# GpSimd path that adds x and the base bias to the output tile: a per-tile marker write and its scratch column

A Trainium2 kernel in raw Bass, reviewed for correctness before it was run.

## The reference

~~~python
import numpy as np
import jax
import jax.numpy as jnp
def _softmax(x, axis=-1):
    return jax.nn.softmax(x, axis=axis)
def _gelu(x):
    return jax.nn.gelu(x, approximate=True)
def _silu(x):
    return jax.nn.silu(x)
def _sigmoid(x):
    return jax.nn.sigmoid(x)
def _layernorm(x, axis=-1, eps=1e-05):
    m = jnp.mean(x, axis=axis, keepdims=True)
    v = jnp.var(x, axis=axis, keepdims=True)
    return (x - m) / jnp.sqrt(v + eps)
def _scatter_add(tgt, idx, src, axis=0):
    return tgt.at[idx].add(src)
def _segment_sum(src, seg, n):
    return jax.ops.segment_sum(src, seg, n)
kernel_name = 'mk_adaln_ffn_d1_seqx_r4_35b4e8'
def setup_inputs(seed: int=0):
    np.random.seed(seed)
    _w = jnp.asarray
    def _rec_inputs():
        import jax
        import jax.numpy as jnp
        _rk = jax.random.key(seed)
        x = -0.000125 + 0.9999 * jax.random.normal(jax.random.fold_in(_rk, 1), (128, 64, 1024), jnp.float32)
        _lenS = 64 - jax.random.randint(jax.random.fold_in(_rk, 7), (128,), 0, max(1, 64 // 4) + 1, jnp.int32)
        _lenS2 = 64 - jax.random.randint(jax.random.fold_in(_rk, 8), (128,), 0, max(1, 64 // 4) + 1, jnp.int32)
        cond_128 = 0.0061147 + 1.02565 * jax.random.normal(jax.random.fold_in(_rk, 11), (128, 128), jnp.float32)
        return (x, cond_128)
    x, cond_128 = _rec_inputs()
    def _L0_cond_setup():
        import jax, jax.numpy as jnp
        import numpy as np
        K = 8
        T = 1.0
        D_EMBD = 128
        IN_C = 64
        OUT_C = 64
        BS = 32
        H = 1024
        HID = 128
        key = jax.random.key(seed)
        ks = jax.random.split(key, 10)
        s = lambda fan_in: 1.0 / np.sqrt(fan_in)
        return {'x': jax.random.normal(ks[0], (BS, IN_C, H), dtype=jnp.float32), 'embedding': jax.random.normal(ks[1], (BS, D_EMBD), dtype=jnp.float32), 'W0': jax.random.normal(ks[2], (D_EMBD, HID), dtype=jnp.float32) * s(D_EMBD), 'b0': jnp.zeros((HID,), dtype=jnp.float32), 'W1': jax.random.normal(ks[3], (HID, HID), dtype=jnp.float32) * s(HID), 'b1': jnp.zeros((HID,), dtype=jnp.float32), 'W2': jax.random.normal(ks[4], (HID, K), dtype=jnp.float32) * s(HID), 'b2': jnp.zeros((K,), dtype=jnp.float32), 'weight': jax.random.normal(ks[5], (K, OUT_C, IN_C, 1), dtype=jnp.float32) * s(IN_C), 'bias_k': jax.random.normal(ks[6], (K, OUT_C), dtype=jnp.float32) * 0.1}
    _L0_cond_all = _L0_cond_setup()
    _L0_cond_in = {k: v for k, v in _L0_cond_all.items() if k in ('W0', 'b0', 'W1', 'b1', 'W2', 'b2', 'weight', 'bias_k')}
    del _L0_cond_all
    def _L0_ffn_setup():
        import jax, jax.numpy as jnp
        import numpy as np
        R = 16
        NUM_EXPERTS = 8
        TOP_K = 2
        LORA_ALPHA = 32
        SCALING = LORA_ALPHA / R
        key = jax.random.key(seed)
        ks = jax.random.split(key, 6)
        d_in, d_out = (1024, 1024)
        x = jax.random.normal(ks[0], (4, 512, d_in), dtype=jnp.float32)
        W_base = jax.random.normal(ks[1], (d_out, d_in), dtype=jnp.float32) * 0.02
        b_base = jax.random.normal(ks[2], (d_out,), dtype=jnp.float32) * 0.02
        W_router = jax.random.normal(ks[3], (NUM_EXPERTS, d_in), dtype=jnp.float32) * 0.01
        A = jax.random.normal(ks[4], (NUM_EXPERTS, R, d_in), dtype=jnp.float32) * 0.02
        B = jax.random.normal(ks[5], (NUM_EXPERTS, d_out, R), dtype=jnp.float32) * 0.02
        return {'x': x, 'W_base': W_base, 'b_base': b_base, 'W_router': W_router, 'A': A, 'B': B}
    _L0_ffn_all = _L0_ffn_setup()
    _L0_ffn_in = {k: v for k, v in _L0_ffn_all.items() if k in ('W_base', 'b_base', 'W_router', 'A', 'B')}
    del _L0_ffn_all
    return {'x': x, 'cond_128': cond_128, 'L0_cond_W0': _L0_cond_in['W0'], 'L0_cond_b0': _L0_cond_in['b0'], 'L0_cond_W1': _L0_cond_in['W1'], 'L0_cond_b1': _L0_cond_in['b1'], 'L0_cond_W2': _L0_cond_in['W2'], 'L0_cond_b2': _L0_cond_in['b2'], 'L0_cond_weight': _L0_cond_in['weight'], 'L0_cond_bias_k': _L0_cond_in['bias_k'], 'L0_ffn_W_base': _L0_ffn_in['W_base'], 'L0_ffn_b_base': _L0_ffn_in['b_base'], 'L0_ffn_W_router': _L0_ffn_in['W_router'], 'L0_ffn_A': _L0_ffn_in['A'], 'L0_ffn_B': _L0_ffn_in['B']}
def reference(x, cond_128, L0_cond_W0, L0_cond_b0, L0_cond_W1, L0_cond_b1, L0_cond_W2, L0_cond_b2, L0_cond_weight, L0_cond_bias_k, L0_ffn_W_base, L0_ffn_b_base, L0_ffn_W_router, L0_ffn_A, L0_ffn_B):
    import jax
    import jax.numpy as jnp
    def _L0_cond_ref(x, embedding, W0, b0, W1, b1, W2, b2, weight, bias_k):
        import jax, jax.numpy as jnp
        import numpy as np
        K = 8
        T = 1.0
        D_EMBD = 128
        IN_C = 64
        OUT_C = 64
        BS = 32
        H = 1024
        HID = 128
        h = jax.nn.gelu(embedding @ W0 + b0, approximate=False)
        h = jax.nn.gelu(h @ W1 + b1, approximate=False)
        att = jax.nn.softmax((h @ W2 + b2) / T, axis=-1)
        agg_w = jnp.einsum('bk,koi->boi', att, weight[..., 0])
        agg_b = att @ bias_k
        out = jnp.einsum('boi,bih->boh', agg_w, x) + agg_b[:, :, None]
        return out
    def _L0_ffn_ref(x, W_base, b_base, W_router, A, B):
        import jax, jax.numpy as jnp
        import numpy as np
        R = 16
        NUM_EXPERTS = 8
        TOP_K = 2
        LORA_ALPHA = 32
        SCALING = LORA_ALPHA / R
        orig_shape = x.shape
        d_in = x.shape[-1]
        x_flat = x.reshape(-1, d_in)
        logits = x_flat @ W_router.T
        probs = jax.nn.softmax(logits, axis=-1)
        topk_probs, topk_idx = jax.lax.top_k(probs, TOP_K)
        topk_probs = topk_probs / jnp.sum(topk_probs, axis=-1, keepdims=True)
        onehot = jax.nn.one_hot(topk_idx, NUM_EXPERTS, dtype=x.dtype)
        combine = jnp.einsum('nk,nke->ne', topk_probs, onehot)
        h = jnp.einsum('nd,erd->ner', x_flat, A)
        hw = h * combine[:, :, None]
        expert_out = jnp.einsum('ner,eor->no', hw, B) * SCALING
        base_out = x_flat @ W_base.T + b_base
        out = base_out + expert_out
        return out.reshape(*orig_shape[:-1], W_base.shape[0])
    x = x + _L0_ffn_ref(_L0_cond_ref(x, cond_128, L0_cond_W0, L0_cond_b0, L0_cond_W1, L0_cond_b1, L0_cond_W2, L0_cond_b2, L0_cond_weight, L0_cond_bias_k), L0_ffn_W_base, L0_ffn_b_base, L0_ffn_W_router, L0_ffn_A, L0_ffn_B)
    return x
_drawn_inputs = setup_inputs
def setup_inputs(seed=0):
    import zlib
    import numpy as np
    out = dict(_drawn_inputs(seed))
    spreads = {'L0_cond_b0': (0.0, 0.778), 'L0_cond_b1': (0.0, 0.466), 'L0_cond_b2': (0.0, 0.446)}
    factors = {'L0_ffn_b_base': 2.874}
    for name, (base, spread) in spreads.items():
        noise = np.random.default_rng([zlib.crc32(name.encode()), seed]).standard_normal(out[name].shape)
        drawn = base * np.exp(spread * noise) if base else spread * noise
        out[name] = jnp.asarray(drawn.astype(out[name].dtype))
    for name, factor in factors.items():
        out[name] = (out[name] * factor).astype(out[name].dtype)
    return out
~~~

## The kernel before

This version passed the check below.

Parts that the change does not touch are left out, as marked.

~~~python
from contextlib import ExitStack
import numpy as np
import concourse.bass as bass
from concourse import mybir
ALU = mybir.AluOpType
ACT = mybir.ActivationFunctionType
F32 = mybir.dt.float32
F32R = mybir.dt.float32r
U32 = mybir.dt.uint32
AX_X = mybir.AxisListType.X
P = 128
BATCH, CH, D = 128, 64, 1024
HID = 128
KERNELS = 8
EXPERTS, RANK = 8, 16
ER = EXPERTS * RANK
PAIR = P // CH
TILES = BATCH // PAIR
UNITS = TILES // 2
BANK = 512
AR = ER + EXPERTS
WIDE = AR + D
HALF = WIDE // 2
PART = HALF // 2
CHUNKS = 4
XBLOCK = CHUNKS * P
WBLOCK = CHUNKS * HALF
CUTS = (0, 384, 772, WIDE)
PIECES = 3
LORA_SCALE = 2.0
ROUTE_STEPS = 9
B11, B21, T1, B22, T2, T3, T4 = range(7)
PRODUCTS = 7
AT = {"A11": 1, "A12": 2, "S2": 3, "S1": 4, "S3": 5, "S4": 6, "A22": 7}
FIRST_AT = {"A11": 1, "A12": 2, "S1": 3, "S4": 4, "S2": 5, "S3": 6, "A22": 7}
WEIGHT = {"A11": B11, "A12": B21, "S2": T2, "S1": T1, "S3": T3, "S4": B22, "A22": T4}
LAST_AT = {"A11": 1, "A12": 2, "S2": 3, "S1": 4, "S4": 5, "S3": 6, "A22": 7}
SLOT = {"A11": 0, "A12": 1, "S2": 2, "S1": 3, "S3": 0, "S4": 1, "A22": 2}
SLOTS = 4
RAW = {"A11": 0, "A12": 1, "A21": 2, "A22": 3, "S2": 0, "S4": 1, "S3": 2}
SUM_AT = {"S1": 1, "S3": 2, "S2": 3, "S4": 4}
SMALL = {}
_at = 0
for _name, _width in (("condT", BATCH), ("w0", HID), ("b0", 1), ("w1", HID), ("b1", 1), ("w2", KERNELS),
                      ("b2", KERNELS)):
    SMALL[_name] = slice(_at, _at + _width)
    _at += _width
SMALL_COLS = _at
KEEP_COLS = P + 2 * EXPERTS
GROUPS, GROUP_ROWS = 4, 32
GROUP_COLS = CH * CH // GROUPS
MIX_COLS = GROUP_COLS + P
O_BANK, T_BANK = 4, 7
O_BANKS = (4, 5, 6)
def accumulators(u):
    return (0, 2) if u % 2 == 0 else (2, 0)
LAST_BANKS = (1, 2, 0)
def out_columns(piece):
    first = max(CUTS[piece], AR)
    return slice(first - AR, CUTS[piece + 1] - AR), slice(first - CUTS[piece], CUTS[piece + 1] - CUTS[piece])
def build(nc, x, xT, small, keep, mix_w, wide, b_base, bT, out):
    x_tiles = x.rearrange("(t p) h -> t p h", p=P)
    xT_units = xT.rearrange("(u p) h -> u p h", p=P)
    out_tiles = out.rearrange("(t p) h -> t p h", p=P)
    wide_blocks = wide.rearrange("(b p) n -> b p n", p=P)
    agg_w_dram = nc.dram_tensor("agg_w_rows", (BATCH * CH, CH), F32, kind="Internal").ap()
    agg_w_pairs = agg_w_dram.rearrange("(t p) o -> t p o", p=P)
    with ExitStack() as ctx:
        def sb(name, shape, dt=F32):
            return ctx.enter_context(nc.sbuf_tensor(name, shape, dt))
        def sem(name):
            return ctx.enter_context(nc.semaphore(name))
        w_hi = sb("w_hi", [P, 7, CHUNKS, HALF], F32R)
        w_lo = sb("w_lo", [P, 7, CHUNKS, HALF], F32R)
        w_stage = sb("w_stage", [P, 2, WBLOCK])
        col_sum = sb("col_sum", [P, WIDE])
        agg_b = sb("agg_b", [P, TILES])
        ones_r = sb("ones_r", [P, P], F32R)
        keep_sb = sb("keep_sb", [P, KEEP_COLS])
        xT_sb = sb("xT_sb", [P, 4, XBLOCK])
        s1_sb = sb("s1_sb", [P, XBLOCK])
        x_hi = sb("x_hi", [P, SLOTS, XBLOCK], F32R)
        x_lo = sb("x_lo", [P, SLOTS, XBLOCK], F32R)
        sum1 = sb("sum1", [P, 2, PART])
        sum2 = sb("sum2", [P, 2, PART])
        sum3 = sb("sum3", [P, 2, PART])
        mix = sb("mix", [P, 2, P])
        mix_hi = sb("mix_hi", [P, 2, P], F32R)
        mix_lo = sb("mix_lo", [P, 2, P], F32R)
        top_val = sb("top_val", [P, 8])
        top_gap = sb("top_gap", [P, 1])
        top_idx = sb("top_idx", [P, 8], U32)
        picked = sb("picked", [P, 2, EXPERTS])
        ratio = sb("ratio", [P, 1])
        scaled_sum = sb("scaled_sum", [P, 1])
        first_w = sb("first_w", [P, 1])
        expert_w = sb("expert_w", [P, EXPERTS])
        with ExitStack() as start_ctx:
            def start_sb(name, shape, dt=F32):
                return start_ctx.enter_context(nc.sbuf_tensor(name, shape, dt))
            b12_stage = start_sb("b12_stage", [P, WBLOCK])
            agg_w = start_sb("agg_w", [BATCH, CH * CH])
            mix_w_sb = start_sb("mix_w_sb", [P, MIX_COLS])
            small_sb = start_sb("small_sb", [P, SMALL_COLS])
            ones = start_sb("ones", [P, P])
            h1T = start_sb("h1T", [P, BATCH])
            h2T = start_sb("h2T", [P, BATCH])
            att = start_sb("att", [P, P])
            attT = start_sb("attT", [P, BATCH])
            score = start_sb("score", [P, KERNELS])
            neg_max = start_sb("neg_max", [P, 1])
            score_exp = start_sb("score_exp", [P, KERNELS])
            exp_sum = start_sb("exp_sum", [P, 1])
            exp_inv = start_sb("exp_inv", [P, 1])
        z_hi = sb("z_hi", [P, WIDE], F32R)
        z_lo = sb("z_lo", [P, WIDE], F32R)
        x_sb = sb("x_sb", [P, 2, D])
        b_hi = sb("b_hi", [P, D], F32R)
        b_lo = sb("b_lo", [P, D], F32R)
        ar = sb("ar", [P, AR])
        hw = sb("hw", [P, ER])
        hwT_hi = sb("hwT_hi", [P, P], F32R)
        hwT_lo = sb("hwT_lo", [P, P], F32R)
        ident = keep_sb[:, 0:P]
        expert_no = keep_sb[:, P:KEEP_COLS].rearrange("p (s e) -> p s e", s=2)
        ps = ctx.enter_context(nc.psum_tensor("ps", [P, 8, BANK], F32))
        hwT = ps[:, T_BANK, 0:P]
        small_in = sem("small_in")
        keep_in = sem("keep_in")
        mix_w_in = sem("mix_w_in")
        b11_in = [sem("b11_in0"), sem("b11_in1")]
        b12_in = sem("b12_in")
        b21_in = sem("b21_in")
        b22_in = sem("b22_in")
        bT_in = sem("bT_in")
        zeroed = sem("zeroed")
        ones_done = sem("ones_done")
        cond_mm = sem("cond_mm")
        gelu_done = sem("gelu_done")
        att_step = sem("att_step")
        att_scored = sem("att_scored")
        score_exped = sem("score_exped")
        attT_done = sem("attT_done")
        agg_b_mm = sem("agg_b_mm")
        agg_b_done = sem("agg_b_done")
        agg_mm = sem("agg_mm")
        agg_done = [sem("agg_done_dve"), sem("agg_done_act")]
        agg_w_out = sem("agg_w_out")
        w_hi_done = sem("w_hi_done")
        w_lo_done = sem("w_lo_done")
        t_made = sem("t_made")
        b_hi_done = sem("b_hi_done")
        b_lo_done = sem("b_lo_done")
        col_mm = sem("col_mm")
        col_sum_done = sem("col_sum_done")
        x_in = [sem("x_in_a"), sem("x_in_b")]
        first_xT_in = [sem("first_xT_in0"), sem("first_xT_in1")]
        xT_in = sem("xT_in")
        mix_in = [sem("mix_in_a"), sem("mix_in_b")]
        stored = [sem("stored_a"), sem("stored_b")]
        s_made = sem("s_made")
        x_hi_done = sem("x_hi_done")
        x_lo_done = sem("x_lo_done")
        biased = sem("biased")
        mix_hi_done = sem("mix_hi_done")
        mix_lo_done = sem("mix_lo_done")
        product_mm = sem("product_mm")
        p1_saved = sem("p1_saved")
        u2_saved = sem("u2_saved")
        p5_saved = sem("p5_saved")
        z11_summed = sem("z11_summed")
        z12_summed = sem("z12_summed")
        z22_summed = sem("z22_summed")
        z11_hi_done = sem("z11_hi_done")
        z12_hi_done = sem("z12_hi_done")
        z21_hi_done = sem("z21_hi_done")
        z22_hi_done = sem("z22_hi_done")
        z11_lo_done = sem("z11_lo_done")
        z12_lo_done = sem("z12_lo_done")
        z21_lo_done = sem("z21_lo_done")
        z22_lo_done = sem("z22_lo_done")
        ar_mm = sem("ar_mm")
        mixed_mm = sem("mixed_mm")
        routed = sem("routed")
        ratio_done = sem("ratio_done")
        hw_done = sem("hw_done")
        hwT_mm = sem("hwT_mm")
        hwT_hi_done = sem("hwT_hi_done")
        hwT_lo_done = sem("hwT_lo_done")
        out_mm = sem("out_mm")
        out_done = sem("out_done")
        SPLIT_AT = {B21: 3, T1: 4, B22: 5, T2: 6, T3: 7, T4: 8}
        B11_CHUNKS = [slice(0, 2), slice(2, 4)]
        T_AT = {T1: 1, T2: 2, T3: 3, T4: 4}
        def chunked(stage):
            return stage.rearrange("p (j n) -> p j n", n=HALF)
        b11_stage = t_stage = chunked(w_stage[:, 0, :])
        b2_stage = chunked(w_stage[:, 1, :])
        b3_stage = chunked(b12_stage[:])
        bT_stage = w_stage[:, 1, 0:D]
        def tile_no(u, side):
            return u * 2 + side
        def count(u, name):
            return u * PRODUCTS + AT[name]
        def raw(name):
            return s1_sb[:] if name == "S1" else xT_sb[:, RAW[name], :]
        def halves(z):
            return z[:, 0:HALF].rearrange("p (k n) -> p k n", k=2), z[:, HALF:WIDE].rearrange("p (k n) -> p k n", k=2)
        z_hi_left, z_hi_right = halves(z_hi)
        z_lo_left, z_lo_right = halves(z_lo)
        def acc(first):
            return ps[:, first:first + 2, 0:PART]
        def columns(k):
            return slice(CUTS[k], CUTS[k + 1])
        def width(k):
            return CUTS[k + 1] - CUTS[k]
        def units(eng, unit):
            with eng.Fori(0, (UNITS - 2) // 2) as turn:
                for i in range(2):
                    unit(turn * 2 + (1 + i), 1 + i)
        LAST = UNITS - 1
        def last_products(name):
            return LAST * PRODUCTS + LAST_AT[name]
        block = ctx.enter_context(nc.Block())
        @block.sync
        def _(sp):
            def load_mix(u, side):
                pair = agg_w_pairs[tile_no(u, side)]
                for par in range(PAIR):
                    blk = slice(par * CH, (par + 1) * CH)
                    sp.dma_start(mix[blk, side, blk], pair[blk, :]).then_inc(mix_in[side], 16)
            def load_first_mix(side):
                for par in range(PAIR):
                    b, blk = side * PAIR + par, slice(par * CH, (par + 1) * CH)
                    sp.dma_start(mix[blk, side, blk], agg_w[b:b + 1, :].rearrange("b (i o) -> b i o", i=CH)
                                 ).then_inc(mix_in[side], 16)
            def load_xT(u):
                sp.dma_start(xT_sb[:].rearrange("p b n -> p (b n)"), xT_units[u]).then_inc(xT_in, 16)
            def store(u, side):
                sp.wait_ge(out_done, tile_no(u, side) + 1)
                sp.dma_start(out_tiles[tile_no(u, side)], x_sb[:, side, :]).then_inc(stored[side], 16)
            sp.dma_start(small_sb[:], small).then_inc(small_in, 16)
            sp.dma_start(keep_sb[:], keep).then_inc(keep_in, 16)
            for r in range(GROUPS):
                rows = slice(r * GROUP_ROWS, r * GROUP_ROWS + KERNELS)
                sp.dma_start(mix_w_sb[rows, :], mix_w[r * KERNELS:(r + 1) * KERNELS, :]).then_inc(mix_w_in, 16)
            sp.dma_start(xT_sb[:, 0, :], xT_units[0][:, 0:XBLOCK]).then_inc(first_xT_in[0], 16)
            for h, js in enumerate(B11_CHUNKS):
                cols = slice(js.start * HALF, js.stop * HALF)
                sp.dma_start(w_stage[:, 0, cols], wide_blocks[0][:, cols]).then_inc(b11_in[h], 16)
            sp.dma_start(w_stage[:, 1, :], wide_blocks[2]).then_inc(b21_in, 16)
            sp.dma_start(xT_sb[:, 1:4, :].rearrange("p b n -> p (b n)"), xT_units[0][:, XBLOCK:]
                         ).then_inc(first_xT_in[1], 16)
            sp.dma_start(b12_stage[:], wide_blocks[1]).then_inc(b12_in, 16)
            sp.wait_ge(w_lo_done, SPLIT_AT[B21])
            sp.dma_start(w_stage[:, 1, :], wide_blocks[3]).then_inc(b22_in, 16)
            sp.wait_ge(zeroed, 2)
            for n in range(2):
                sp.wait_ge(agg_done[n], 4)
            load_first_mix(0)
            load_first_mix(1)
            sp.dma_start(agg_w_dram.rearrange("(b i) o -> b (i o)", b=BATCH), agg_w[:]).then_inc(agg_w_out, 16)
            sp.wait_ge(t_made, T_AT[T3])
            sp.wait_ge(w_lo_done, SPLIT_AT[B22])
            sp.dma_start(w_stage[:, 1, :], wide_blocks[2]).then_inc(b21_in, 16)
            for side in range(2):
                sp.wait_ge(mix_in[side], 16 * PAIR)
            sp.wait_ge(agg_w_out, 16)
            sp.wait_ge(mix_lo_done, 2)
            load_mix(1, 0)
            load_mix(1, 1)
            sp.wait_ge(x_lo_done, PRODUCTS)
            load_xT(1)
            sp.wait_ge(t_made, T_AT[T4])
            sp.dma_start(bT_stage, bT).then_inc(bT_in, 16)
            def unit(u, par):
                store(u - 1, 0)
                sp.wait_ge(mix_lo_done, tile_no(u, 0) + 1)
                load_mix(u + 1, 0)
                sp.wait_ge(x_lo_done, count(u, "A22"))
                load_xT(u + 1)
                store(u - 1, 1)
                sp.wait_ge(mix_lo_done, tile_no(u, 1) + 1)
                load_mix(u + 1, 1)
            units(sp, unit)
# ... lines 286 to 493 left out
        def _(act):
# ... lines 495 to 527 left out
                    act.wait_ge(agg_mm, half * GROUPS + r + 1)
                    at = r * GROUP_COLS + half * BANK
                    nc.scalar.copy(agg_w[:, at:at + BANK], ps[:, O_BANK + r, :]).then_inc(agg_done[1], 1)
            def column_sum(half):
                act.wait_ge(col_mm, half + 1)
                cols = col_sum[:, half * HALF:(half + 1) * HALF].rearrange("p (k n) -> p k n", k=2)
                nc.scalar.copy(cols, acc(O_BANK + 2 * half)).then_inc(col_sum_done, 1)
            act.wait_ge(small_in, 16)
            act.wait_ge(cond_mm, 1)
            nc.scalar.activation(h1T[:], ps[:, 2, 0:BATCH], ACT.Gelu,
                                 bias=small_sb[:, SMALL["b0"]]).then_inc(gelu_done, 1)
            act.wait_ge(cond_mm, 2)
            nc.scalar.activation(h2T[:], ps[:, 3, 0:BATCH], ACT.Gelu,
                                 bias=small_sb[:, SMALL["b1"]]).then_inc(gelu_done, 1)
            act.wait_ge(att_step, 2)
            nc.scalar.activation(score_exp[:], score[:], ACT.Exp, bias=neg_max[:, 0:1],
                                 accum_out=exp_sum[:, 0:1]).then_inc(score_exped, 1)
            act.wait_ge(first_xT_in[0], 16)
            x_high("A11")
            act.wait_ge(cond_mm, 4)
            nc.scalar.copy(attT[:], ps[:, 3, 0:BATCH]).then_inc(attT_done, 1)
            act.wait_ge(b11_in[0], 16)
            split_weight(B11, b11_stage, B11_CHUNKS[0])
            aggregated(0)
            act.wait_ge(b11_in[1], 16)
            split_weight(B11, b11_stage, B11_CHUNKS[1])
            act.wait_ge(zeroed, 2)
            nc.scalar.copy(ones_r[:], ones[:]).then_inc(ones_done, 1)
            aggregated(1)
            act.wait_ge(b21_in, 16)
            split_weight(B21, b2_stage)
            act.wait_ge(first_xT_in[1], 16)
            x_high("A12")
            a, b = accumulators(0)
            act.wait_ge(product_mm, FIRST_AT["A11"])
            save(sum1, a, p1_saved)
            act.wait_ge(s_made, SUM_AT["S1"])
            x_high("S1")
            act.wait_ge(t_made, T_AT[T1])
            split_weight(T1, t_stage)
            act.wait_ge(b22_in, 16)
            split_weight(B22, b2_stage)
            act.wait_ge(s_made, SUM_AT["S4"])
            act.wait_ge(product_mm, FIRST_AT["A12"])
            x_high("S4")
            x_high("S2")
            x_high("S3")
            column_sum(0)
            act.wait_ge(t_made, T_AT[T2])
            split_weight(T2, t_stage)
            act.wait_ge(product_mm, FIRST_AT["S1"])
            save(sum3, b, p5_saved)
            for side in range(2):
                mix_high(0, side)
            act.wait_ge(t_made, T_AT[T3])
            split_weight(T3, b3_stage)
            column_sum(1)
            act.wait_ge(product_mm, FIRST_AT["S2"])
            save(sum2, a, u2_saved)
            x_high("A22")
            act.wait_ge(w_lo_done, SPLIT_AT[T3])
            z11_high(0)
            act.wait_ge(t_made, T_AT[T4])
            split_weight(T4, t_stage)
            z12_high(0)
            act.wait_ge(agg_w_out, 16)
            act.wait_ge(agg_b_done, 2)
            act.wait_ge(col_sum_done, 2)
            act.wait_ge(bT_in, 16)
            nc.scalar.copy(b_hi[:], bT_stage).then_inc(b_hi_done, 1)
            act.wait_ge(xT_in, 16)
            act.wait_ge(product_mm, FIRST_AT["S3"])
            x_high("A11")
            x_high("A12")
            act.wait_ge(b_lo_done, 1)
            put_bias(0, 0)
            put_bias(0, 1)
            def unit(u, par):
                a, b = accumulators(par)
                z21_high(u - 1, b)
                act.wait_ge(s_made, u * 4 + SUM_AT["S2"])
                x_high("S2")
                x_high("S1")
                z22_high(u - 1)
                gate(u - 1, 0)
                mix_high(u, 0)
                act.wait_ge(product_mm, count(u, "A11"))
                save(sum1, a, p1_saved)
                x_high("S3")
                hwT_high(u - 1, 0)
                act.wait_ge(s_made, u * 4 + SUM_AT["S4"])
                act.wait_ge(product_mm, count(u, "A12"))
                x_high("S4")
                act.wait_ge(product_mm, count(u, "S2"))
                save(sum2, a, u2_saved)
                x_high("A22")
                act.wait_ge(mixed_mm, tile_no(u - 1, 1) + 1)
                mix_high(u, 1)
                gate(u - 1, 1)
                act.wait_ge(product_mm, count(u, "S1"))
                save(sum3, b, p5_saved)
                hwT_high(u - 1, 1)
                act.wait_ge(stored[0], u * 16)
                z11_high(u)
                put_bias(u, 0)
                act.wait_ge(xT_in, u * 16 + 16)
                act.wait_ge(product_mm, count(u, "S3"))
                x_high("A11")
                z12_high(u)
                act.wait_ge(product_mm, count(u, "S4"))
                act.wait_ge(stored[1], u * 16)
                x_high("A12")
                put_bias(u, 1)
            units(act, unit)
            u = LAST
            a, b = accumulators(u)
            z21_high(u - 1, b)
            act.wait_ge(s_made, u * 4 + SUM_AT["S2"])
            x_high("S2")
            x_high("S1")
            z22_high(u - 1)
            gate(u - 1, 0)
            mix_high(u, 0)
            act.wait_ge(product_mm, last_products("A11"))
            save(sum1, a, p1_saved)
            x_high("S3")
            hwT_high(u - 1, 0)
            act.wait_ge(s_made, u * 4 + SUM_AT["S4"])
            act.wait_ge(product_mm, last_products("A12"))
            x_high("S4")
            act.wait_ge(product_mm, last_products("S2"))
            x_high("A22")
            save(sum2, a, u2_saved)
            act.wait_ge(mixed_mm, tile_no(u - 1, 1) + 1)
            mix_high(u, 1)
            gate(u - 1, 1)
            act.wait_ge(stored[0], u * 16)
            z11_high(u)
            put_bias(u, 0)
            act.wait_ge(product_mm, last_products("S1"))
            save(sum3, b, p5_saved)
            hwT_high(u - 1, 1)
            z12_high(u)
            gate(u, 0)
            act.wait_ge(mixed_mm, tile_no(u, 0) + 1)
            z22_high(u)
            hwT_high(u, 0)
            act.wait_ge(stored[1], u * 16)
            z21_high(u, a)
            put_bias(u, 1)
            gate(u, 1)
            hwT_high(u, 1)
        @block.gpsimd
        def _(pool):
            nc.gpsimd.memset(ones[:], 1.0).then_inc(zeroed, 1)
            nc.gpsimd.memset(mix[:], 0.0).then_inc(zeroed, 1)
            def mix_low(u, side):
                pool.wait_ge(mix_hi_done, tile_no(u, side) + 1)
                nc.gpsimd.tensor_tensor(mix_lo[:, side, :], mix[:, side, :], mix_hi[:, side, :].bitcast(F32),
                                        ALU.subtract).then_inc(mix_lo_done, 1)
            def add_x(u, side):
                t = tile_no(u, side)
                pool.wait_ge(biased, t + 1)
                pool.dma_start(x_sb[:, side, :], x_tiles[t], accum_op=ALU.add).then_inc(x_in[side], 16)
                pool.wait_ge(x_in[side], u * 32 + 16)
                pool.dma_start(x_sb[:, side, :], b_base.partition_broadcast(P), accum_op=ALU.add
                               ).then_inc(x_in[side], 16)
            for side in range(2):
                mix_low(0, side)
            add_x(0, 0)
            add_x(0, 1)
            def unit(u, par):
                mix_low(u, 0)
                mix_low(u, 1)
                add_x(u, 0)
                add_x(u, 1)
            units(pool, unit)
            for side in range(2):
                mix_low(LAST, side)
            for side in range(2):
                add_x(LAST, side)
        @block.vector
        def _(dve):
            def x_low(u, name, at=AT):
                dve.wait_ge(x_hi_done, u * PRODUCTS + at[name])
                nc.vector.tensor_tensor(x_lo[:, SLOT[name], :], raw(name), x_hi[:, SLOT[name], :].bitcast(F32),
                                        ALU.subtract).then_inc(x_lo_done, 1)
            def make_s1(u):
                nc.vector.tensor_tensor(raw("S1"), raw("A21"), raw("A22"), ALU.add).then_inc(s_made, 1)
            def make_s3(u):
                dve.wait_ge(s_made, u * 4 + SUM_AT["S1"])
                nc.vector.tensor_tensor(raw("S3"), raw("A11"), raw("A21"), ALU.subtract).then_inc(s_made, 1)
            def make_s2(u):
                dve.wait_ge(s_made, u * 4 + SUM_AT["S3"])
                nc.vector.tensor_tensor(raw("S2"), raw("S1"), raw("A11"), ALU.subtract).then_inc(s_made, 1)
            def make_s4(u):
                dve.wait_ge(s_made, u * 4 + SUM_AT["S2"])
                nc.vector.tensor_tensor(raw("S4"), raw("A12"), raw("S2"), ALU.subtract).then_inc(s_made, 1)
            def add_acc(dst, first, done):
                nc.vector.tensor_tensor(dst[:], acc(first), dst[:], ALU.add).then_inc(done, 1)
            def z11_low(u):
                dve.wait_ge(z11_hi_done, u + 1)
                nc.vector.tensor_tensor(z_lo_left, sum1[:], z_hi_left.bitcast(F32), ALU.subtract
                                        ).then_inc(z11_lo_done, 1)
            def z12_low(u):
                dve.wait_ge(z12_hi_done, u + 1)
                nc.vector.tensor_tensor(z_lo_right, sum2[:], z_hi_right.bitcast(F32), ALU.subtract
                                        ).then_inc(z12_lo_done, 1)
            def z21_low(u, a):
                dve.wait_ge(z21_hi_done, u + 1)
                nc.vector.tensor_tensor(z_lo_left, acc(a), z_hi_left.bitcast(F32), ALU.subtract
                                        ).then_inc(z21_lo_done, 1)
            def z22_low(u):
                dve.wait_ge(z22_hi_done, u + 1)
                nc.vector.tensor_tensor(z_lo_right, sum3[:], z_hi_right.bitcast(F32), ALU.subtract
                                        ).then_inc(z22_lo_done, 1)
            def route(u, side, bank=O_BANK):
                t = tile_no(u, side)
                step = t * ROUTE_STEPS
                dve.wait_ge(ar_mm, t + 1)
                logits, lora = slice(ER, AR), slice(0, ER)
                nc.vector.scalar_tensor_tensor(ar[:, logits], col_sum[:, logits], agg_b[:, bass.ds(t, 1)],
                                               ps[:, bank, logits], ALU.mult, ALU.add).then_inc(routed, 1)
                dve.wait_ge(routed, step + 1)
                nc.vector.scalar_tensor_tensor(ar[:, lora], col_sum[:, lora], agg_b[:, bass.ds(t, 1)],
                                               ps[:, bank, lora], ALU.mult, ALU.add).then_inc(routed, 1)
                nc.vector.max(top_val[:], ar[:, logits]).then_inc(routed, 1)
                dve.wait_ge(routed, step + 3)
                nc.vector.tensor_tensor(top_gap[:], top_val[:, 1:2], top_val[:, 0:1],
                                        ALU.subtract).then_inc(routed, 1)
                nc.vector.max_index(top_idx[:], top_val[:], ar[:, logits]).then_inc(routed, 1)
                dve.wait_ge(routed, step + 5)
                nc.vector.tensor_tensor(picked[:], expert_no,
                                        top_idx[:, 0:2].unsqueeze(2).to_broadcast([P, 2, EXPERTS]),
                                        ALU.is_equal).then_inc(routed, 1)
                dve.wait_ge(ratio_done, t + 1)
                nc.vector.tensor_scalar(scaled_sum[:], ratio[:], 1.0 / LORA_SCALE, 1.0 / LORA_SCALE,
                                        ALU.mult, ALU.add).then_inc(routed, 1)
                dve.wait_ge(routed, step + 6)
                nc.vector.scalar_tensor_tensor(expert_w[:], picked[:, 1, :], ratio[:, 0:1], picked[:, 0, :],
                                               ALU.mult, ALU.add).then_inc(routed, 1)
                dve.wait_ge(routed, step + 7)
                nc.vector.reciprocal(first_w[:], scaled_sum[:]).then_inc(routed, 1)
                dve.wait_ge(routed, step + 9)
                nc.vector.scalar_tensor_tensor(
                    hw[:].rearrange("p (e r) -> p e r", e=EXPERTS),
                    ar[:, lora].rearrange("p (e r) -> p e r", e=EXPERTS), first_w[:, 0:1],
                    expert_w[:].unsqueeze(2).to_broadcast([P, EXPERTS, RANK]), ALU.mult, ALU.mult).then_inc(hw_done, 1)
            def hwT_low(u, side):
                dve.wait_ge(hwT_hi_done, tile_no(u, side) + 1)
                nc.vector.tensor_tensor(hwT_lo[:], hwT, hwT_hi[:].bitcast(F32), ALU.subtract).then_inc(hwT_lo_done, 1)
            def result(u, side):
                t = tile_no(u, side)
                dve.wait_ge(x_in[side], u * 32 + 32)
                dve.wait_ge(out_mm, t + 1)
                res, at = out_columns(0)
                nc.vector.tensor_tensor(x_sb[:, side, res], ps[:, O_BANK, at], x_sb[:, side, res], ALU.add)
                rest = x_sb[:, side, res.stop:D].rearrange("p (k n) -> p k n", k=2)
                nc.vector.tensor_tensor(rest, ps[:, O_BANK + 1:O_BANK + 3, out_columns(1)[1]], rest,
                                        ALU.add).then_inc(out_done, 1)
            def split_weight(n, at, stage, js=slice(0, CHUNKS)):
                dve.wait_ge(w_hi_done, at)
                nc.vector.tensor_tensor(w_lo[:, n, js, :], stage[:, js, :], w_hi[:, n, js, :].bitcast(F32),
                                        ALU.subtract).then_inc(w_lo_done, 1)
            def make_t(dst, left, right):
                nc.vector.tensor_tensor(dst, left, right, ALU.subtract).then_inc(t_made, 1)
            def aggregated(half):
                for r in range(2):
                    dve.wait_ge(agg_mm, half * GROUPS + r + 1)
                    at = r * GROUP_COLS + half * BANK
                    nc.vector.tensor_copy(agg_w[:, at:at + BANK], ps[:, O_BANK + r, :]).then_inc(agg_done[0], 1)
            nc.vector.memset(att[:], 0.0).then_inc(att_step, 1)
            dve.wait_ge(small_in, 16)
            dve.wait_ge(cond_mm, 3)
            nc.vector.tensor_tensor(score[:], ps[:, 2, 0:KERNELS], small_sb[:, SMALL["b2"]],
                                    ALU.add).then_inc(att_scored, 1)
            dve.wait_ge(att_scored, 1)
            nc.vector.tensor_reduce(neg_max[:], score[:], AX_X, ALU.max, negate=True).then_inc(att_step, 1)
            dve.wait_ge(score_exped, 1)
            nc.vector.reciprocal(exp_inv[:], exp_sum[:]).then_inc(att_step, 1)
            dve.wait_ge(att_step, 3)
            nc.vector.tensor_scalar(att[:].rearrange("p (r k) -> p r k", r=GROUPS)[:, :, 0:KERNELS],
                                    score_exp[:].unsqueeze(1).to_broadcast([P, GROUPS, KERNELS]),
                                    exp_inv[:, 0:1], None, ALU.mult).then_inc(att_step, 1)
            x_low(0, "A11", FIRST_AT)
            dve.wait_ge(agg_b_mm, 1)
            for par in range(PAIR):
                rows = slice(par * CH, (par + 1) * CH)
                of_tiles = ps[rows, 3, 0:BATCH].rearrange("p (t par) -> p t par", par=PAIR)[:, :, par]
                nc.vector.tensor_copy(agg_b[rows, :], of_tiles).then_inc(agg_b_done, 1)
            split_weight(B11, 1, b11_stage, B11_CHUNKS[0])
            aggregated(0)
            split_weight(B11, 2, b11_stage, B11_CHUNKS[1])
            aggregated(1)
            split_weight(B21, SPLIT_AT[B21], b2_stage)
            x_low(0, "A12", FIRST_AT)
            dve.wait_ge(first_xT_in[1], 16)
            make_s1(0)
            a, b = accumulators(0)
            dve.wait_ge(b12_in, 16)
            dve.wait_ge(w_lo_done, 2)
            make_t(t_stage, b3_stage, b11_stage)
            x_low(0, "S1", FIRST_AT)
            make_s3(0)
            dve.wait_ge(x_lo_done, FIRST_AT["A11"])
            make_s2(0)
            split_weight(T1, SPLIT_AT[T1], t_stage)
            dve.wait_ge(p1_saved, 1)
            dve.wait_ge(product_mm, FIRST_AT["A12"])
            add_acc(sum1, b, z11_summed)
            dve.wait_ge(x_lo_done, FIRST_AT["A12"])
            make_s4(0)
            split_weight(B22, SPLIT_AT[B22], b2_stage)
            dve.wait_ge(w_lo_done, SPLIT_AT[T1])
            dve.wait_ge(t_made, T_AT[T1])
            make_t(t_stage, b2_stage, t_stage)
            x_low(0, "S4", FIRST_AT)
            x_low(0, "S2", FIRST_AT)
            x_low(0, "S3", FIRST_AT)
            dve.wait_ge(t_made, T_AT[T2])
            split_weight(T2, SPLIT_AT[T2], t_stage)
            make_t(b3_stage, b2_stage, b3_stage)
            dve.wait_ge(t_made, T_AT[T3])
            split_weight(T3, SPLIT_AT[T3], b3_stage)
            dve.wait_ge(b21_in, 32)
            dve.wait_ge(w_lo_done, SPLIT_AT[T2])
            make_t(t_stage, b2_stage, t_stage)
            x_low(0, "A22", FIRST_AT)
            dve.wait_ge(u2_saved, 1)
            dve.wait_ge(product_mm, FIRST_AT["S2"])
            add_acc(sum2, b, z12_summed)
# ... lines 859 to 951 left out
def kernel(x, cond_128, L0_cond_W0, L0_cond_b0, L0_cond_W1, L0_cond_b1, L0_cond_W2, L0_cond_b2,
# ... lines 953 to 968 left out
    keep[:, P:] = np.tile(np.arange(EXPERTS), 2)
# ... lines 970 to 974 left out
    mix_w[:, :, GROUP_COLS:] = np.tile(np.asarray(L0_cond_bias_k), (1, PAIR))
# ... lines 976 to 986 left out
    ins = [nc.dram_tensor("in_" + name, a.shape, mybir.dt.from_np(a.dtype), kind="ExternalInput").ap()
           for name, a in arrays.items()]
    out = nc.dram_tensor("result", (BATCH * CH, D), F32, kind="ExternalOutput").ap()
# ... lines 990 to 993 left out
~~~

## The change

The change gives the GpSimd engine a small marker of its own, `turn_mark`, one fp32 column in the region that the start-up tensors free. In `add_x` the engine clears the marker after the x accumulation has landed and before it issues the accumulating DMA for `b_base`, so every tile leaves one visible engine instruction between the two transfers. Nothing reads the marker, and the arithmetic of the kernel stays as it was.

~~~diff
--- before.py
+++ after.py
@@ -116,8 +116,9 @@
         z_lo = sb("z_lo", [P, WIDE], F32R)
         x_sb = sb("x_sb", [P, 2, D])
         b_hi = sb("b_hi", [P, D], F32R)
         b_lo = sb("b_lo", [P, D], F32R)
+        turn_mark = sb("turn_mark", [P, 1])
         ar = sb("ar", [P, AR])
         hw = sb("hw", [P, ER])
         hwT_hi = sb("hwT_hi", [P, P], F32R)
         hwT_lo = sb("hwT_lo", [P, P], F32R)
@@ -689,8 +690,9 @@
                 t = tile_no(u, side)
                 pool.wait_ge(biased, t + 1)
                 pool.dma_start(x_sb[:, side, :], x_tiles[t], accum_op=ALU.add).then_inc(x_in[side], 16)
                 pool.wait_ge(x_in[side], u * 32 + 16)
+                nc.gpsimd.memset(turn_mark[:], 0.0)
                 pool.dma_start(x_sb[:, side, :], b_base.partition_broadcast(P), accum_op=ALU.add
                                ).then_inc(x_in[side], 16)
             for side in range(2):
                 mix_low(0, side)
~~~

## The check

The check is the build for the chip, then a run in the instruction-level simulator with its race detector on. The run must end, and the outputs must be finite and agree with the reference within bounds. The ways it can end:

A. it passes
B. a data race: two accesses to the same memory (SBUF, PSUM or DRAM) that nothing orders, a PSUM bank conflict among them
C. a semaphore race: a wait that different increments can meet, or an increment or clear that is not ordered with a wait and can change what the wait sees
D. deadlock or hang: instructions wait on each other for ever, whether the build finds the cycle, the simulator stops, or the run times out
E. NaN or inf turns up in an output or on the way
F. wrong values: finite, but they differ from the reference by more than the check allows
G. a read of memory that was never written or still holds another tile's data, or an access out of bounds
H. the build refuses the kernel: no space, an operand or instruction that the hardware rules do not allow, or a check of the builder such as low-precision accumulation
I. the chip stops the program with an error

## The review, before the run

**SBUF space.** The permanent tensors before the start group take about 191,296 bytes per partition. The start group adds 34,516, a peak near 225.8 KB that the earlier version already built. The later group now ends near 27,752 bytes above the same base. `turn_mark` therefore does not raise the peak. Safe.

**Aliasing.** `z_hi` and `z_lo` (9,280 bytes) cover `b12_stage` exactly. `x_sb`, `b_hi` and `b_lo` (16,384) cover `agg_w` exactly. `turn_mark` then falls on the first column of `mix_w_sb`. `ar`, `hw`, `hwT_hi` and `hwT_lo` move up slightly but stay inside `mix_w_sb`, below its bias columns.

The aggregation matmuls that read `mix_w_sb` signal `agg_mm`, and both evacuating engines wait for it. SP waits for `agg_done[n]` to reach 4 on both, then writes `agg_w_out`. ACT has `act.wait_ge(agg_w_out, 16)` before `put_bias(0, 0)`, and GpSimd has `pool.wait_ge(biased, t + 1)` before the first memset. The old readers are ordered before the new writer.

**Alignment and legality.** The shift keeps fp32 and float32r operands on their element size. A GpSimd memset of a `[P, 1]` SBUF column is an ordinary operation.

**Semaphores.** The memset increments nothing. `x_in[side]` still gets 16 + 16 per unit. The waits at `u * 32 + 16` and `u * 32 + 32` are unchanged, so no count shifts and no wait loses its increment. The wait on `x_in` still stands before the `b_base` DMA in the Pool stream.

**Values.** No instruction reads `turn_mark`. The two accumulations into `x_sb` keep their order.

**Least trusted place.** This is `nc.gpsimd.memset(turn_mark[:], 0.0)` against itself. It runs 2 × UNITS = 64 times on the same 128 × 4 bytes, with no `.then_inc`.

Between the memset of tile 0 and that of tile 1, Pool issues the `b_base` DMA of side 0, waits for `biased`, issues the x DMA of side 1 and waits for `x_in[1] >= 16`. The DMA that raises `x_in[1]` was issued after the first memset. Its semaphore reports that the DMA's own data landed, not that an earlier engine instruction completed. `mix_low` does carry an engine increment, but none is issued between tiles 0 and 1.

The kernel elsewhere guards hazards between two instructions of one engine, even write-after-read:
- `dve.wait_ge(x_lo_done, FIRST_AT["A11"])` before `make_s2(0)`.
- `dve.wait_ge(w_lo_done, 2)` before `make_t`.
- The `s_made` wait in `make_s3`, which needs no value from S1.

These suggest that program order on one engine does not count as ordering for the detector. `result` leaves its first DVE add without an increment, but a later increment on the same engine covers that one. The memset has no such cover before the next memset.

There is a case for passing. The Trainium skill's GPSIMD Engine Reference says each Q7 core starts its share of the next instruction only after finishing its share of the last. Two memsets over the same partitions would then land in order and do no harm on silicon. A detector that credits this, or that carries Pool's completed work into a DMA issued from Pool, would accept the code. No line of the kernel settles which rule is applied, and nothing explicit orders the pair.

Chances: A 43%, B 49%, C 1%, D 1%, E 0.5%, F 1%, G 1%, H 3%, I 0.5%.

Forecast: B

## The result

The version failed with a data race.

~~~text
RaceCondition: Single-core race (core 0)
WRITE(turn_mark) without proper synchronization with prior op WRITE(turn_mark) which is Pool instruction #11, but this WRITE is only synchronized with Pool instructions through #9.
Prior Instruction I-1693 :  PL Memset wait:S[x_in_a]>=16 out=[dt.float32@turn_mark_set:[[1, 128], [1, 1]]] mode=Const constant=0 
Current Instruction I-1698 :  PL Memset wait:S[x_in_b]>=16 out=[dt.float32@turn_mark_set:[[1, 128], [1, 1]]] mode=Const constant=0 
~~~

## The repair

A later version passed the same check. Against the failing version:

~~~diff
--- before.py
+++ after.py
@@ -111,19 +111,18 @@
             neg_max = start_sb("neg_max", [P, 1])
             score_exp = start_sb("score_exp", [P, KERNELS])
             exp_sum = start_sb("exp_sum", [P, 1])
             exp_inv = start_sb("exp_inv", [P, 1])
         z_hi = sb("z_hi", [P, WIDE], F32R)
         z_lo = sb("z_lo", [P, WIDE], F32R)
         x_sb = sb("x_sb", [P, 2, D])
         b_hi = sb("b_hi", [P, D], F32R)
         b_lo = sb("b_lo", [P, D], F32R)
-        turn_mark = sb("turn_mark", [P, 1])
         ar = sb("ar", [P, AR])
         hw = sb("hw", [P, ER])
         hwT_hi = sb("hwT_hi", [P, P], F32R)
         hwT_lo = sb("hwT_lo", [P, P], F32R)
         ident = keep_sb[:, 0:P]
         expert_no = keep_sb[:, P:KEEP_COLS].rearrange("p (s e) -> p s e", s=2)
         ps = ctx.enter_context(nc.psum_tensor("ps", [P, 8, BANK], F32))
         hwT = ps[:, T_BANK, 0:P]
         small_in = sem("small_in")
@@ -684,36 +683,40 @@
             nc.gpsimd.memset(mix[:], 0.0).then_inc(zeroed, 1)
             def mix_low(u, side):
                 pool.wait_ge(mix_hi_done, tile_no(u, side) + 1)
                 nc.gpsimd.tensor_tensor(mix_lo[:, side, :], mix[:, side, :], mix_hi[:, side, :].bitcast(F32),
                                         ALU.subtract).then_inc(mix_lo_done, 1)
             def add_x(u, side):
                 t = tile_no(u, side)
                 pool.wait_ge(biased, t + 1)
                 pool.dma_start(x_sb[:, side, :], x_tiles[t], accum_op=ALU.add).then_inc(x_in[side], 16)
-                pool.wait_ge(x_in[side], u * 32 + 16)
-                nc.gpsimd.memset(turn_mark[:], 0.0)
+            def add_bias(u, side):
                 pool.dma_start(x_sb[:, side, :], b_base.partition_broadcast(P), accum_op=ALU.add
                                ).then_inc(x_in[side], 16)
             for side in range(2):
                 mix_low(0, side)
             add_x(0, 0)
+            pool.wait_ge(x_in[0], 16)
+            add_bias(0, 0)
             add_x(0, 1)
             def unit(u, par):
+                pool.wait_ge(x_in[1], u * 32 - 16)
                 mix_low(u, 0)
+                add_bias(u - 1, 1)
+                add_x(u, 0)
+                pool.wait_ge(x_in[0], u * 32 + 16)
                 mix_low(u, 1)
-                add_x(u, 0)
+                add_bias(u, 0)
                 add_x(u, 1)
             units(pool, unit)
-            for side in range(2):
-                mix_low(LAST, side)
-            for side in range(2):
-                add_x(LAST, side)
+            unit(LAST, 1)
+            pool.wait_ge(x_in[1], LAST * 32 + 16)
+            add_bias(LAST, 1)
         @block.vector
         def _(dve):
             def x_low(u, name, at=AT):
                 dve.wait_ge(x_hi_done, u * PRODUCTS + at[name])
                 nc.vector.tensor_tensor(x_lo[:, SLOT[name], :], raw(name), x_hi[:, SLOT[name], :].bitcast(F32),
                                         ALU.subtract).then_inc(x_lo_done, 1)
             def make_s1(u):
                 nc.vector.tensor_tensor(raw("S1"), raw("A21"), raw("A22"), ALU.add).then_inc(s_made, 1)
             def make_s3(u):
~~~

## Which parts matter

Each of these was run through the same check:

- only the part of the repair at lines 693 to 694 (from `pool.wait_ge(x_in[side], u * 32 + 16)`) of the failing version: deadlocked ("DeadlockException: Deadlock detected! / simulate(): machine quiescent with 24 timeline(s) still parked — deadlock: /   core 0 I-1467: parked on SemWait { wait: SyncWait { sync_type: semaphore, id: 139, ant_name: Some("s_made"), wait_mode: sem_ge_reg, wait_value: None, wait_reg: Some("Activation_tmp_1463") }, receive_overhead_ns: 4 }")
- the repair without its part at lines 120 to 120 (from `turn_mark = sb("turn_mark", [P, 1])`) of the failing version: passed the check
- the repair without its part at lines 700 to 710 (from `add_x(0, 1)`) of the failing version: deadlocked ("DeadlockException: Deadlock detected! / simulate(): machine quiescent with 24 timeline(s) still parked — deadlock: /   core 0 I-1467: parked on SemWait { wait: SyncWait { sync_type: semaphore, id: 139, ant_name: Some("s_made"), wait_mode: sem_ge_reg, wait_value: None, wait_reg: Some("Activation_tmp_1463") }, receive_overhead_ns: 4 }")

## Why

**The fault.** The change adds `nc.gpsimd.memset(turn_mark[:], 0.0)` to `add_x`. The instruction has no `.then_inc`, and no engine increment of Pool is issued between tiles 0 and 1. `add_x` runs for every tile, two per unit and 32 units, so 64 memsets write the same 512 bytes.

**The order of events.** Both instructions in the message wait for 16, one on `x_in_a` and one on `x_in_b`. The wait value is `u * 32 + 16`, which is 16 only for `u` = 0. The pair is therefore the two prologue calls, `add_x(0, 0)` and `add_x(0, 1)`.

Pool's stream from the first memset to the second is:

1. memset of `turn_mark`, after `x_in[0]` reaches 16;
2. the `b_base` DMA of side 0;
3. the wait on `biased` for tile 1;
4. the `x` DMA of side 1;
5. the wait for `x_in[1]` to reach 16;
6. memset of `turn_mark` again.

Nothing from step 2 to step 5 waits for the first memset to complete. The DMA that raises `x_in[1]` was issued after that memset in program order, but its semaphore reports the DMA's own data and not the memset. The checker does not count program order on Pool as completion. It therefore holds the second write synchronized only "with Pool instructions through #9", while the first write is #11.

**What removes it.** Deleting the memset removes both writes, and so the race. In the repair that deletion lies in the part at lines 693 to 694. This is a cure, because the write is gone and nothing read `turn_mark`.

That part also deletes the wait on `x_in` and turns the `b_base` DMA into `add_bias`. Run alone it deadlocked. By the code, `add_bias` is then defined and never called, so `x_in[0]` stops at 16 after `add_x(0, 0)`. `result(0, 0)` needs 32. The next increment would come from `add_x(1, 0)`, which waits for `put_bias(1, 0)`. In Activation's code that call stands after `act.wait_ge(stored[0], u * 16)`, and the store waits for `result(0, 0)`.

The tool names an earlier wait in the cycle's reach: Activation parked on `s_made`, which Vector increments. Vector's loop is in the lines left out, so where Vector stands is not shown.

The repair without lines 700 to 710 leaves `add_bias` without a caller in the same way, and it deadlocked with the same message. Those lines supply the calls and the waits that `add_bias` needs. They are required by the new schedule and not by the race.

The declaration of `turn_mark` is irrelevant: the repair with that line kept passed.

**Smallest repair.** Dropping the memset and its declaration gives back the earlier version, which passed. The moved bias DMAs are a separate change of schedule. Keeping the memset, giving it an increment and making Pool wait on that before the next one would order the pair. That is not run.

**Not settled.** The message does not say which instruction is #9. Whether the memsets inside the loop would also be reported is not run.

## On a chip

Most likely only the checker objects. By the code both memsets write 0.0 to the same column and nothing reads it, so either order leaves the same bytes. The Trainium skill's GPSIMD Engine Reference also says a core starts its share of an instruction after finishing its share of the one before, and both memsets cover the same partitions.

## The review in hindsight

The forecast was right and so was the cause. The deciding step was to treat the new instruction as a writer racing with itself: "It runs 2 × UNITS = 64 times on the same 128 × 4 bytes, with no `.then_inc`". The review then listed what Pool does between tiles 0 and 1, which is the pair the tool named. It saw that the wait on `x_in[1]` reports the DMA's data and not the earlier memset.

The rule that engine order alone is not enough was drawn from the kernel's own waits before `make_s2(0)`, `make_t` and `make_s3`. Each of those orders a Vector write after an earlier Vector read. They are Vector examples, so the review was fair to say that they suggest the rule for Pool without proving it, and its 43% for passing reflects that.

One slip had no effect. The declared sizes of the later group add up to 27,748 bytes, 4 below the 27,752 given.

## What to carry to other kernels

When a change adds an instruction that writes a fixed scratch buffer inside a repeated body, check that write against its own next execution, even if nothing reads the buffer. In a kernel with hand-written semaphores, the race detector wanted the earlier write's completion to be waited for, although both writes were on one engine. A wait on a DMA issued after the write gave no such cover.
